# A change to a kernel

A Trainium2 kernel in raw Bass. Each change is traced through the code before it is run; then its result is given, and at the end why.

## The inputs

From the reference program:

~~~python
kernel_name = 'mk_vit_tower_cls_d4_tok_img256_r4_d806f5'
~~~

The reference program's inputs, by name, type and shape:

~~~text
x: float32 [8, 1, 1024, 64]
cls_tok: float32 [1, 1, 64]
L0_tok_d_gamma_batched: float32 [1024, 1024]
L0_tok_Wq: float32 [64, 64]
L0_tok_bq: float32 [64]
L0_tok_Wk: float32 [64, 64]
L0_tok_bk: float32 [64]
L0_tok_Wv: float32 [64, 64]
L0_tok_bv: float32 [64]
L0_tok_Wo: float32 [64, 64]
L0_tok_bo: float32 [64]
L0_tok_prelu_a: float32 []
L0_attn_Wq: float32 [64, 256]
L0_attn_Wkv: float32 [64, 512]
L0_attn_Wout: float32 [256, 64]
L0_attn_bout: float32 [64]
L0_attn_Wg: float32 [64, 256]
L0_attn_bg: float32 [256]
L0_attn_lq1: float32 [16]
L0_attn_lk1: float32 [16]
L0_attn_lq2: float32 [16]
L0_attn_lk2: float32 [16]
L0_attn_ln_gamma: float32 [32]
L0_attn_ln_beta: float32 [32]
L0_ffn_attention_mask: float32 [8, 1, 1, 1024]
L0_ffn_wr: float32 [64, 1]
L0_ffn_br: float32 [1]
L0_ffn_w1: float32 [64, 256]
L0_ffn_b1: float32 [256]
L0_ffn_w2: float32 [256, 64]
L0_ffn_b2: float32 [64]
L1_attn_Wq_comp: float32 [64, 64]
L1_attn_Wkv_comp: float32 [64, 64]
L1_attn_Wqc: float32 [64, 48]
L1_attn_Wqr: float32 [64, 16]
L1_attn_Wkc: float32 [64, 48]
L1_attn_Wkr: float32 [64, 16]
L1_attn_Wv: float32 [64, 64]
L1_ffn_weight: float32 [1, 8, 64, 64]
L1_ffn_proj_w: float32 [8, 64]
L1_ffn_proj_b: float32 [8]
L1_ffn_scale: float32 [1, 1, 64]
L2_attn_qkv_w: float32 [64, 192]
L2_attn_qkv_b: float32 [192]
L2_attn_proj_w: float32 [64, 64]
L2_attn_proj_b: float32 [64]
L2_attn_rpb_table: float32 [127, 8]
L2_ffn_Wg: float32 [64, 8]
L2_ffn_bg: float32 [8]
L2_ffn_W1: float32 [8, 64, 256]
L2_ffn_b1: float32 [8, 256]
L2_ffn_W2: float32 [8, 256, 64]
L2_ffn_b2: float32 [8, 64]
L3_attn_Wq: float32 [64, 64]
L3_attn_Wk: float32 [64, 64]
L3_attn_Wv: float32 [64, 64]
L3_ffn_ln1_w: float32 [64]
L3_ffn_ln2_w: float32 [64]
L3_ffn_wq: float32 [64, 64]
L3_ffn_wk: float32 [32, 64]
L3_ffn_wv: float32 [32, 64]
L3_ffn_wo: float32 [64, 64]
L3_ffn_router_w: float32 [8, 64]
L3_ffn_w1: float32 [8, 170, 64]
L3_ffn_w2: float32 [8, 64, 170]
L3_ffn_w3: float32 [8, 170, 64]
~~~

## The kernel

This version passes the check below. Parts that the changes do not touch are left out, as marked.

~~~python
import math
from contextlib import ExitStack, contextmanager
import concourse.bass as bass
from concourse import mybir
B, T0, D = 8, 1024, 64
T = T0 + 1
PT, NT = 114, 9
TP = PT * NT
NC, CW = 3, 342
TPB = 8
LAMBDA_INIT = 0.8 - 0.6 * math.exp(-0.3)
CAPACITY = T // 2 - 1
# ... lines 13 to 18 left out
def build(nc, A, scratch, out, stop_after=LAST):
# ... lines 20 to 25 left out
        return stack.enter_context(nc.sbuf_tensor(name, shape, dt))
    @contextmanager
    def step(*names):
        used = pool_sems[0:len(names)]
        with nc.Block() as block:
            yield (block, *used)
        nc.all_engine_barrier(sems_to_clear=range(used[0].num, used[-1].num + 1))
    def chain(eng, sem):
        count = [0]
        def link(ins):
            count[0] += 1
            ins.then_inc(sem, 1)
            eng.wait_ge(sem, count[0])
        return link
    with stack:
        PS = stack.enter_context(nc.psum_tensor("PS", [128, 8, 512], fp32))
        ident = sb("ident", [128, 128])
        ident_bf = sb("ident_bf", [128, 128], bf16)
        flip = sb("flip", [PT, PT])
        mask_q = sb("mask_q", [PT, CW], bf16)
        mask_k = sb("mask_k", [PT, CW], bf16)
        mask_cols = sb("mask_cols", [PT, TP])
        mask_diag = sb("mask_diag", [PT, CW])
        earlier = sb("earlier", [PT, 2 * TP], bf16)
        select_o = sb("select_o", [128, 128], bf16)
        fold = sb("fold", [128, D])
        minus_half = sb("minus_half", [PT, NT])
        ones_row = sb("ones_row", [1, PT])
        real_row = sb("real_row", [PT, 1])
        split1 = sb("split1", [24, 1])
        split2 = sb("split2", [24, 1])
        gammaT = sb("gammaT", [128, 8, T0])
        bias_q = sb("bias_q", [PT, 2, 8, RPB])
        bias_k = sb("bias_k", [PT, 2, 8, 128])
        wsign = sb("wsign", [24, 64 * 64], bf16)
        W = {}
        for name, cols in (("tWq", 64), ("tWk", 64), ("tWv", 64), ("tWo", 64), ("aWg", 256), ("wr", 1), ("rWg", 8),
                           ("qkv", 192), ("wproj", 64)):
            W[name] = sb("w_" + name, [65, cols])
        for name, cols in (("aWq", 256), ("aWk", 256), ("aWv", 256), ("cq", 64), ("ckv", 64), ("lq", 64), ("lqs", 64),
                           ("lk", 64), ("lks", 64), ("lv", 64), ("gWq", 64), ("gWk", 64), ("gWv", 64), ("fq", 64),
                           ("fqs", 64), ("fk", 32), ("fks", 32), ("fv", 32), ("fo", 64), ("router", 8)):
            W[name] = sb("w_" + name, [64, cols])
        gate_w = sb("gate_w", [65, 24])
        aWout = sb("aWout", [128, 2, 64])
        aBout = sb("aBout", [1, 64])
        lam_in = sb("lam_in", [PT, 4, 16])
        lam = sb("lam", [PT, 8])
        ln_g = sb("ln_g", [PT, 32])
        ln_b = sb("ln_b", [PT, 32])
        prelu = sb("prelu", [64, 1])
        bscale = sb("bscale", [64, 1])
        rms1 = sb("rms1", [64, 1])
        rms2 = sb("rms2", [64, 1])
        rope = sb("rope", [64, 4, TP])
        wr_b = sb("wr_b", [65, PT])
        h = sb("h", [PT, NT, D])
        xn = sb("xn", [PT, NT, D])
        sq = sb("sq", [PT, NT, D])
        stat = sb("stat", [PT, 4, 72])
        xT = sb("xT", [65, TP])
        FA = sb("FA", [128, 2, TP])
        FB = sb("FB", [128, 2, TP])
        parts = sb("parts", [128, 3, 2 * TP], bf16)
        qk = [(sb("q_pair0", [128, 2, TP], bf16), sb("k_pair0", [128, 2, TP], bf16)),
              tuple(parts[:, s, :].rearrange("p (u n) -> p u n", u=2) for s in (0, 1)),
              tuple(FB[:, s, :].bitcast(bf16).rearrange("p (u n) -> p u n", u=2) for s in (0, 1))]
        vv = sb("vv", [PT, NT, 8 * 33])
        P = sb("P", [128, 4, TP])
        att = sb("att", [PT, NT, 256])
        att_rows = att[:, :, :].rearrange("p t n -> p (t n)")
        q65, k65 = att_rows[0:65, 0:TP], att_rows[0:65, TP:2 * TP]
        gates = sb("gates", [PT, NT, 256])
        tmp = sb("tmp", [PT, NT, 256])
        negmax = sb("negmax", [PT, 2, NT])
        partmax = sb("partmax", [PT, 2 * NT, NC])
        mparts = sb("mparts", [2 * NT, 3, PT], bf16)
        wd = sb("wd", [PT, 8, NT])
        vpair = sb("vpair", [PT, 2, NT, 33])
        stat_rows = sb("stat_rows", [2 * NT, PT])
# ... lines 106 to 112 stand in the diff
        scr_qa, scr_ka, scr_qb, scr_kb, scr_qc, scr_kc, scr_t, scr_w = scratch
        def bcast(ap, n):
            return ap.unsqueeze(2).to_broadcast([ap.shape[0], ap.shape[1], n])
        loads = [(W["tWq"][0:64, :], A["L0_tok_Wq"]), (W["tWq"][64:65, :], A["L0_tok_bq"]),
                 (W["tWk"][0:64, :], A["L0_tok_Wk"]), (W["tWk"][64:65, :], A["L0_tok_bk"]),
                 (W["tWv"][0:64, :], A["L0_tok_Wv"]), (W["tWv"][64:65, :], A["L0_tok_bv"]),
                 (W["tWo"][0:64, :], A["L0_tok_Wo"]), (W["tWo"][64:65, :], A["L0_tok_bo"]),
                 (W["aWq"][:, :], A["L0_attn_Wq"]), (W["aWk"][:, :], A["L0_attn_Wkv"][:, 0:256]),
                 (W["aWv"][:, :], A["L0_attn_Wkv"][:, 256:512]),
                 (W["aWg"][0:64, :], A["L0_attn_Wg"]), (W["aWg"][64:65, :], A["L0_attn_bg"]),
                 (W["wr"][0:64, :], A["L0_ffn_wr"]), (W["wr"][64:65, :], A["L0_ffn_br"]),
                 (W["rWg"][0:64, :], A["L2_ffn_Wg"]), (W["rWg"][64:65, :], A["L2_ffn_bg"]),
                 (W["qkv"][0:64, :], A["L2_attn_qkv_w"]), (W["qkv"][64:65, :], A["L2_attn_qkv_b"]),
                 (W["wproj"][0:64, :], A["L2_attn_proj_w"]), (W["wproj"][64:65, :], A["L2_attn_proj_b"]),
                 (W["cq"][:, :], A["L1_attn_Wq_comp"]), (W["ckv"][:, :], A["L1_attn_Wkv_comp"]),
                 (W["lq"][:, 0:48], A["L1_attn_Wqc"]), (W["lq"][:, 48:64], A["L1_attn_Wqr"]),
                 (W["lqs"][:, 0:48], A["L1_attn_Wqc"]), (W["lqs"][:, 48:64], A["L1_attn_Wqr_swapped"]),
                 (W["lk"][:, 0:48], A["L1_attn_Wkc"]), (W["lk"][:, 48:64], A["L1_attn_Wkr"]),
                 (W["lks"][:, 0:48], A["L1_attn_Wkc"]), (W["lks"][:, 48:64], A["L1_attn_Wkr_swapped"]),
                 (W["lv"][:, :], A["L1_attn_Wv"]),
                 (W["gWq"][:, :], A["L3_attn_WqT"]), (W["gWk"][:, :], A["L3_attn_WkT"]), (W["gWv"][:, :], A["L3_attn_WvT"]),
                 (W["fq"][:, :], A["L3_ffn_wqT"]), (W["fqs"][:, :], A["L3_ffn_wqT_rotated"]),
                 (W["fk"][:, :], A["L3_ffn_wkT"]), (W["fks"][:, :], A["L3_ffn_wkT_rotated"]),
                 (W["fv"][:, :], A["L3_ffn_wvT"]), (W["fo"][:, :], A["L3_ffn_woT"]), (W["router"][:, :], A["L3_ffn_routerT"]),
                 (aWout[:, :, :], A["L0_attn_Wout"].rearrange("(g p) n -> p g n", p=128)), (aBout[:, :], A["L0_attn_bout"]),
                 (ln_g[:, :], A["L0_attn_ln_gamma"].to_broadcast([PT, 32])),
                 (ln_b[:, :], A["L0_attn_ln_beta"].to_broadcast([PT, 32])),
                 (prelu[:, :], A["L0_tok_prelu_a"].to_broadcast([64, 1])),
                 (bscale[:, :], A["L1_ffn_scale"]), (rms1[:, :], A["L3_ffn_ln1_w"]), (rms2[:, :], A["L3_ffn_ln2_w"]),
                 (rope[:, :, :], A["rope"])]
        loads += [(lam_in[:, n, :], A["L0_attn_" + v].to_broadcast([PT, 16])) for n, v in enumerate(("lq1", "lk1", "lq2", "lk2"))]
        for part in range(3):
            loads += [(gate_w[0:64, 8 * part:8 * part + 8], A["L1_ffn_proj_wT"]), (gate_w[64:65, 8 * part:8 * part + 8], A["L1_ffn_proj_b"])]
        with step("weights_loaded", "zeroed", "made") as (block, weights_loaded, zeroed, made):
            @block.sync
            def _(sp):
                for dst, src in loads:
                    sp.dma_start(dst, src).then_inc(weights_loaded, 16)
                sp.wait_ge(weights_loaded, 16 * len(loads))
            @block.gpsimd
            def _(pool):
                cleared = [(t, 0.0) for t in (ident, ident_bf, flip, mask_q, mask_k, mask_diag, mask_cols, select_o)]
                cleared += [(t, 1.0) for t in (earlier, real_row, split1, split2, ones_row)] + [(minus_half, -0.5)]
                clear = chain(pool, zeroed)
                for t, value in cleared:
                    clear(nc.gpsimd.memset(t[tuple(slice(None) for _ in t.shape)], value))
                clear(nc.gpsimd.memset(xT[64:65, :], 1.0))
                link = chain(pool, made)
                def where(ap, compare, fill, base, pattern, channel):
                    link(nc.gpsimd.affine_select(out=ap, in_=ap, compare_op=compare, fill=fill, base=base,
                                                 pattern=pattern, channel_multiplier=channel))
                for m in (ident, ident_bf):
                    where(m[:, :], ALU.not_equal, 1.0, 0, [[-1, 128]], 1)
                where(flip[:, :], ALU.not_equal, 1.0, 1 - PT, [[1, PT]], 1)
                where(mask_q[:, :], ALU.is_ge, NEG, 0, [[-1, CW]], 1)
                where(mask_k[:, :], ALU.is_ge, NEG, PT - CW, [[1, CW]], -1)
                where(mask_cols[:, :], ALU.is_gt, -1e10, 0, [[-1, TP]], 1)
                where(mask_cols[:, T:TP], ALU.is_gt, NEG, -1, [[-1, 1]], 0)
                where(mask_diag[:, :], ALU.is_gt, -1e10, 0, [[-1, CW]], 1)
                where(mask_diag[:, :], ALU.is_gt, NEG, PT, [[-1, CW]], 0)
                where(earlier[:, :], ALU.is_gt, 0.0, TP, [[-1, 2 * TP]], 1)
                where(real_row[:, :], ALU.is_gt, 0.0, PT - 1, [[0, 1]], -1)
                where(split1[:, :], ALU.is_ge, 0.0, -8, [[0, 1]], 1)
                where(split2[:, :], ALU.is_ge, 0.0, -16, [[0, 1]], 1)
                link(nc.gpsimd.memset(select_o[0:64, 62:63], 1.0))
                link(nc.gpsimd.memset(select_o[64:128, 63:64], 1.0))
        with step("made", "raised", "loaded", "stored") as (block, made, raised, loaded, stored):
            table = FA[0:8, 0, 0:384]
            flipped = FA[0:8, 1, 0:384]
            raw = FB[0:8, 0, 0:2 * RPB + 1]
            @block.sync
            def _(sp):
                sp.dma_start(raw[:, 0:RPB], A["rpbT"]).then_inc(loaded, 16)
                sp.dma_start(raw[:, RPB:2 * RPB], A["rpbT_flipped"]).then_inc(loaded, 16)
                sp.wait_ge(made, 11)
                sp.dma_start(scr_t[0], table).then_inc(stored, 16)
                sp.dma_start(scr_t[1], flipped).then_inc(stored, 16)
                sp.wait_ge(stored, 32)
            @block.vector
            def _(dve):
# ... lines 193 to 213 left out
        with step("loaded", "split") as (block, loaded, split):
            whole = FB[0:24, :, :].rearrange("p a n -> p (a n)")
# ... lines 216 to 229 left out
            def _(dve):
                dve.wait_ge(loaded, 16 * (12 + 32))
                link = chain(dve, split)
                for q, buf in enumerate((P[0:24, 0, 0:1024], FA[0:24, 0, 0:1024], P[0:24, 1, 0:1024], FA[0:24, 1, 0:1024])):
                    dst = wsign[:, 1024 * q:1024 * q + 1024]
                    work = FB[0:24, 0, 0:1024]
# ... lines 236 to 275 left out
        def token_banks(width, terms, consume):
            per = min(512 // width, NT)
            def unit(t0, t1):
                def fill(bank):
                    for t in range(t0, t1):
                        pairs = terms(t)
                        for n, (lhsT, rhs) in enumerate(pairs):
                            last = nc.tensor.matmul(bank[0:PT, width * (t - t0):width * (t - t0 + 1)], lhsT, rhs, start=(n == 0), stop=(n == len(pairs) - 1))
                    return last
                return fill, lambda bank: consume(t0, t1, bank[0:PT, 0:width * (t1 - t0)].rearrange("p (t n) -> p t n", n=width))
# ... lines 286 to 301 left out
        def token_products(width, terms, consume, on="vector"):
            with step("product", "consumed") as (block, product, consumed):
                through_banks(block, product, consumed, token_banks(width, terms, consume), on)
        def tile(ap, t):
            return ap[:, PT * t:PT * t + PT]
        def chunk(ap, c):
            return ap[:, CW * c:CW * c + CW]
        def normalise(src, dst, layer, eps):
            with step("linked", "variance", "rstd") as (block, linked, variance, rstd):
                @block.vector
                def _(dve):
                    link = chain(dve, linked)
                    base = src
                    if layer:
                        link(nc.vector.reduce_sum(stat[:, 0, 0:NT], src, AX.X))
                        link(nc.vector.tensor_scalar_mul(stat[:, 1, 0:NT], stat[:, 0, 0:NT], -1.0 / D))
                        link(nc.vector.tensor_tensor(dst, src, bcast(stat[:, 1, 0:NT], D), ALU.add))
                        base = dst
                    link(nc.vector.tensor_tensor(sq[:, :, :], base, base, ALU.mult))
                    link(nc.vector.reduce_sum(stat[:, 2, 0:NT], sq[:, :, :], AX.X))
                    nc.vector.tensor_scalar(stat[:, 3, 0:NT], stat[:, 2, 0:NT], 1.0 / D, eps, ALU.mult, ALU.add).then_inc(variance, 1)
                    dve.wait_ge(rstd, 1)
                    link(nc.vector.tensor_tensor(dst, base, bcast(stat[:, 0, 0:NT], D), ALU.mult))
                @block.gpsimd
                def _(pool):
                    pool.wait_ge(variance, 1)
                    nc.gpsimd.tensor_tensor(stat[:, 0, 0:NT], stat[:, 3, 0:NT], minus_half[:, :], ALU.pow).then_inc(rstd, 1)
        def to_features(src, rows, dst, pad=True, scale=None):
            with step("transposed", "copied") as (block, transposed, copied):
                @block.tensor
                def _(pe):
                    for g, s in enumerate(src):
                        for t in range(NT):
                            last = nc.tensor.transpose(PS[0:rows, 3 * g + t // 3, PT * (t % 3):PT * (t % 3) + PT], s[:, t, :],
                                                       ident[0:PT, 0:PT])
                            if t % 3 == 2:
                                last.then_inc(transposed, 1)
                @block.vector
                def _(dve):
                    for g, d in enumerate(dst):
                        for c in range(NC):
                            dve.wait_ge(transposed, 3 * g + c + 1)
                            if scale is None:
                                nc.vector.tensor_copy(chunk(d, c), PS[0:rows, 3 * g + c, 0:CW]).then_inc(copied, 1)
                            else:
                                nc.vector.tensor_scalar_mul(chunk(d, c), PS[0:rows, 3 * g + c, 0:CW], scale).then_inc(copied, 1)
                    if pad:
                        dve.wait_ge(copied, 3 * len(dst))
                        for d in dst:
                            nc.vector.tensor_copy(d[:, T:TP], d[:, 0:1]).then_inc(copied, 1)
        def add_to_h(t0, t1, tiles):
            return nc.vector.tensor_tensor(h[:, t0:t1, :], h[:, t0:t1, :], tiles, ALU.add)
        def copy_chunk(dst, rows):
            return lambda g, c, bank: nc.scalar.activation(chunk(dst[g], c), bank[0:rows, :], ACT.Copy)
        def store_stacked(x, rows, groups, scr, splits, scale=1.0, beside=()):
            flat = x[0:rows, 0:groups, :].rearrange("p g n -> p (g n)")
            P1, P2, P3 = (parts[0:rows, s, 0:groups * TP] for s in range(3))
            with step("linked", "stored", "product", "consumed") as (block, linked, stored, product, consumed):
                if beside:
                    through_banks(block, product, consumed, beside, "scalar")
                @block.vector
                def _(dve):
                    link = chain(dve, linked)
                    if scale != 1.0:
                        link(nc.vector.tensor_scalar_mul(flat, flat, scale))
                    link(nc.vector.tensor_copy(P1, flat))
                    link(nc.vector.tensor_tensor(flat, flat, P1, ALU.subtract))
                    link(nc.vector.tensor_copy(P2, flat))
                    link(nc.vector.tensor_tensor(P3, flat, P2, ALU.subtract))
                @block.sync
                def _(sp):
                    count = 0
                    for slot, part in sorted(enumerate(splits), key=lambda sp_: sp_[1]):
                        sp.wait_ge(linked, (0, 1, 3, 4)[part + 1] + (scale != 1.0))
                        for g in range(groups):
                            sp.dma_start(scr.rearrange("h r s n -> (h r) s n")[rows * g:rows * g + rows, slot, :],
                                         parts[0:rows, part, TP * g:TP * g + TP]).then_inc(stored, 16)
                            count += 1
                    sp.wait_ge(stored, 16 * count)
        def attention_step(K, causal, bias, width, shared, maxima_of, values_of, before, load_next, combine):
            units_a = [(u, t, c) for u in range(2) for t in range(NT) for c in range(t // 3 + 1 if causal else NC)] if maxima_of else []
# ... lines 383 to 388 stand in the diff
                return sum(g[0] <= j for g in groups)
            def ring(j, u, c):
                first = (j % 2 * 2 + u) * TP + CW * c
                return P[0:PT, :, :].rearrange("p a n -> p (a n)")[:, first:first + CW]
            def place(u):
                return 64 * u
            with step("scores_a", "taken", "scores_b", "raised", "summed", "copied", "max_ready", "max_transposed", "max_split",
                      "max_stored", "out_transposed", "linked", "combined", "values_ready", "next_loaded") as (
                    block, scores_a, taken, scores_b, raised, summed, copied, max_ready, max_transposed, max_split,
                    max_stored, out_transposed, linked, combined, values_ready, next_loaded):
                @block.sync
                def _(sp):
                    if load_next:
                        load_next(sp, next_loaded)
                        sp.wait_ge(next_loaded, 16 * 4)
                    if maxima_of:
                        q = maxima_of[0]
                        sp.wait_ge(max_split, 1)
                        for u in range(2):
                            for part in range(3):
                                sp.dma_start(q[K + part:K + part + 1, u, :].rearrange("o (t n) -> o t n", n=PT),
                                             mparts[NT * u:NT * u + NT, part, :]).then_inc(max_stored, 16)
                        sp.wait_ge(max_stored, 16 * 6)
                @block.gpsimd
                def _(pool):
                    if values_of:
                        v, i = values_of[3:5]
                        for u in range(1 if shared else 2):
                            nc.gpsimd.tensor_copy(vpair[:, u, :, 0:width], v(i, u)).then_inc(values_ready, 1)
                @block.tensor
                def _(pe):
                    def query_major(n):
                        u, t, c = units_a[n]
                        q, k, heads = maxima_of[0:3]
                        if n >= BANKS_A:
                            pe.wait_ge(taken, n - BANKS_A + 1)
                        o = PS[0:PT, BANKS_B + n % BANKS_A, :]
                        masked = causal and c == t // 3
                        biased = bias and t < 2 and c == 2
                        last = nc.tensor.matmul(o[:, 0:CW], tile(q[0:K, u], t), chunk(k[0:K, u], c), start=True, stop=not (masked or biased))
                        if masked:
                            r = PT * (t % 3)
                            last = nc.tensor.matmul(o[:, r:CW], ident_bf[0:PT, 0:PT], mask_q[:, 0:CW - r], start=False, stop=True)
                        if biased:
                            k0 = RPB0 - 2 * CW
                            last = nc.tensor.matmul(o[:, k0:k0 + RPB], flip[:, :], bias_q[:, t, heads[u], :], start=False, stop=True)
                        last.then_inc(scores_a, 1)
                    def key_major(n):
                        j, c, u = units_b[n]
                        q, k, heads, v, i = values_of
                        if n >= BANKS_B:
                            pe.wait_ge(raised, n - BANKS_B + 1)
                        o = PS[0:PT, n % BANKS_B, :]
                        masked = causal and c == j // 3
                        biased = bias and j >= 7 and c == 0
                        last = nc.tensor.matmul(o[:, 0:CW], tile(k[0:K + 3, u], j), chunk(q[0:K + 3, u], c), start=True, stop=not (masked or biased))
                        if masked:
                            r = PT * (j % 3)
                            last = nc.tensor.matmul(o[:, 0:r + PT], ident_bf[0:PT, 0:PT], mask_k[:, CW - PT - r:CW], start=False, stop=True)
                        if biased:
                            last = nc.tensor.matmul(o[:, 0:128], flip[:, :], bias_k[:, j - 7, heads[u], :], start=False, stop=True)
                        last.then_inc(scores_b, 1)
                    def weigh(g):
                        if g == 0:
                            pe.wait_ge(values_ready, 1 if shared else 2)
                            if before is not None:
                                pe.wait_ge(combined, 2)
                        j, c, _ = groups[g]
                        pe.wait_ge(raised, 2 * g + 2)
                        for u in range(2):
                            p0 = place(u)
                            last = nc.tensor.matmul(PS[p0:p0 + width, 5 + c, 0:CW], vpair[:, 0 if shared else u, j, 0:width], ring(j, u, c),
                                                    start=(j == 0), stop=(j == (3 * c + 2 if causal else NT - 1)))
                        last.then_inc(summed, 1)
                    def transpose_sums():
                        for t in range(NT):
                            last = nc.tensor.transpose(PS[0:PT, 5 + t // 3, 97 * (t % 3):97 * (t % 3) + 97], tile(sums, t), ident[0:97, 0:97])
                        last.then_inc(out_transposed, 1)
                    def transpose_maxima():
                        pe.wait_ge(max_ready, 1)
                        nc.tensor.transpose(PS[0:2 * NT, 3, 0:PT], negmax[:, :, :].rearrange("p u t -> p (u t)"), ident[0:PT, 0:PT]).then_inc(max_transposed, 1)
                    a = g = 0
                    if not maxima_of and not values_of:
                        transpose_sums()
                    for n in range(len(units_b)):
                        key_major(n)
                        while a < min(len(units_a), (n + 1) * AHEAD // 4):
                            query_major(a)
                            a += 1
                        if n == 1 and before is not None:
# ... lines 479 to 485 stand in the diff
                        weigh(g)
                    if not values_of:
                        for a in range(a, len(units_a)):
                            query_major(a)
                        if maxima_of:
                            transpose_maxima()
                def copy_sums(eng, u):
                    whole = sums[64 * u:64 * u + width]
                    for c in range(NC):
                        eng.wait_ge(summed, max(n for n, g in enumerate(groups) if g[1] == c) + 1)
                        dst, src = chunk(whole, c), PS[place(u):place(u) + width, 5 + c, 0:CW]
                        (nc.scalar.activation(dst, src, ACT.Copy) if u == 0 else nc.vector.tensor_copy(dst, src)).then_inc(copied, 1)
                @block.scalar
                def _(act):
                    for n, (j, c, u) in enumerate(units_b):
                        act.wait_ge(scores_b, n + 1)
                        if j >= 2:
                            act.wait_ge(summed, summed_before(j - 2))
                        nc.scalar.activation(ring(j, u, c), PS[0:PT, n % BANKS_B, 0:CW], ACT.Exp).then_inc(raised, 1)
                    if values_of:
                        copy_sums(act, 0)
                @block.vector
                def _(dve):
                    link, read = chain(dve, linked), chain(dve, combined)
                    def combine_before(u):
                        if u == 0:
                            dve.wait_ge(out_transposed, 1)
                        combine(link, read, before[-1], u, PS[0:PT, 5:8, 0:3 * 97].rearrange("p a (b n) -> p a b n", n=97)[:, :, :, 64 * u:64 * u + width])
                    after = {2: 0, 5: 1} if units_a else {}
                    if before is not None and not units_a:
                        combine_before(0)
                        combine_before(1)
                    for n, (u, t, c) in enumerate(units_a):
                        dve.wait_ge(scores_a, n + 1)
                        nc.vector.tensor_reduce(partmax[:, NT * u + t, c:c + 1], PS[0:PT, BANKS_B + n % BANKS_A, 0:CW], AX.X, ALU.max).then_inc(taken, 1)
                        if before is not None and n in after:
                            combine_before(after[n])
                    if maxima_of:
                        dve.wait_ge(taken, len(units_a))
                        nc.vector.tensor_reduce(negmax[:, :, :].rearrange("p u t -> p (u t)"), partmax[:, :, :], AX.X, ALU.max, negate=True).then_inc(max_ready, 1)
                        dve.wait_ge(max_transposed, 1)
                        rows = PS[0:2 * NT, 3, 0:PT]
                        p1, p2, p3 = (mparts[:, s, :] for s in range(3))
                        rest = stat_rows[:, :]
                        link(nc.vector.tensor_copy(p1, rows))
                        link(nc.vector.tensor_tensor(rest, rows, p1, ALU.subtract))
                        link(nc.vector.tensor_copy(p2, rest))
                        nc.vector.tensor_tensor(p3, rest, p2, ALU.subtract).then_inc(max_split, 1)
                    if values_of:
                        copy_sums(dve, 1)
        sums = FA[0:97, 0, :]
        def stacked_attention(nh, d, scr_q, scr_k, shared_keys, width, shared_values, causal, bias, combine):
            K = 6 * d
            pairs = nh // 2
            def v_of(i, u):
                n = nh // 2 if shared_values else nh
                heads = vv[:, :, 0:n * width].rearrange("p t (h n) -> p h t n", n=width)
                return heads[:, i if shared_values else i * 2 + u]
            def load(sp, i, turn, sem):
                q, k = qk[turn % 3]
                for u in range(2):
                    sp.dma_start(q[0:K, u, :], scr_q.rearrange("h r s n -> h (r s) n")[i * 2 + u]).then_inc(sem, 16)
                    sp.dma_start(k[0:K, u, :], scr_k.rearrange("h r s n -> h (r s) n")[i if shared_keys else i * 2 + u]).then_inc(sem, 16)
            with step("ones_written", "cleared", "loaded") as (block, ones_written, cleared, loaded):
                base = K // 32 * 32
                @block.gpsimd
                def _(pool):
                    nc.gpsimd.memset(qk[1][1][base:base + 32, :, :], 1.0).then_inc(cleared, 1)
                @block.vector
                def _(dve):
                    nc.vector.memset(qk[0][1][base:base + 32, :, :], 1.0).then_inc(ones_written, 1)
                    nc.vector.memset(qk[2][1][base:base + 32, :, :], 1.0).then_inc(cleared, 1)
                    nc.vector.memset(FA[0:97, 0, :], 0.0).then_inc(cleared, 1)
                    nc.vector.memset(partmax[:, :, :], NEG).then_inc(cleared, 1)
                @block.sync
                def _(sp):
                    sp.wait_ge(ones_written, 1)
                    load(sp, 0, 0, loaded)
                    sp.wait_ge(loaded, 16 * 4)
            def run(place, i=None, following=None):
                looped = i is not None
                if not looped:
                    i, following = place, place + 2
                def side(n):
                    if looped or 0 <= i + n < pairs:
                        return (*qk[(place + n) % 3], [(i + n) * 2, (i + n) * 2 + 1], v_of, i + n)
                loads = looped or following < pairs
                attention_step(K, causal, bias, width, shared_values, side(1), side(0), side(-1),
                               (lambda sp, sem: load(sp, following, place + 2, sem)) if loads else None, combine)
            run(-1)
            run(0)
            turns = 2 if pairs == 8 else 0
            if turns:
                with nc.Fori(0, turns) as turn:
                    run(1, turn * 3 + 1, turn * 3 + 3)
                    run(2, turn * 3 + 2, turn * 3 + 4)
                    run(3, turn * 3 + 3, turn * 2 + 5)
            for i in range(1 + 3 * turns, pairs + 1):
                run(i)
        def nine(ap):
            return ap.rearrange("p (a b) n -> p a b n", b=3) if len(ap.shape) == 3 else ap.rearrange("p (a b) -> p a b", b=3)
        def over(ap, n):
            return ap.unsqueeze(3).to_broadcast([*ap.shape, n])
        def mask_pad_values(ap):
            with step("masked") as (block, masked):
                @block.vector
                def _(dve):
                    nc.vector.tensor_scalar_mul(ap, ap, real_row[:, :]).then_inc(masked, 1)
        def set_ones(ap):
            with step("set") as (block, done):
                @block.gpsimd
                def _(pool):
                    nc.gpsimd.memset(ap, 1.0).then_inc(done, 1)
        def experts(count, hidden, func, w1_of, b1_of, w3_of, w2_of, b2_all):
            F = hidden // 2
            K = 65 if b1_of else 64
            n_loads = 3 + bool(b1_of) + bool(w3_of)
            gate_rows = gates[:, :, :].rearrange("p t n -> p (t n)")
# ... lines 604 to 610 stand in the diff
                row = scr_w[e:e + 1, :] if isinstance(e, int) else scr_w.rearrange("e (o n) -> e o n", o=1)[e]
                sp.dma_start(wa[0:64, 0, 0:hidden], w1_of(e)).then_inc(sem, 16)
                sp.dma_start(wb[0:F, :, :], w2_of(e)).then_inc(sem, 16)
                sp.dma_start(routing[turn % 2][0:F, :], row.to_broadcast([F, TP])).then_inc(sem, 16)
                if b1_of:
                    sp.dma_start(wa[64:65, 0, 0:hidden], b1_of(e)).then_inc(sem, 16)
                if w3_of:
                    sp.dma_start(wa[0:64, 1, 0:hidden], w3_of(e)).then_inc(sem, 16)
            with step("transposed", "copied", "stored", "loaded") as (block, transposed, copied, stored, loaded):
                @block.tensor
                def _(pe):
                    nc.tensor.transpose(PS[0:count * NT, 0, 0:PT], wd[:, 0:count, :].rearrange("p e t -> p (e t)"), ident[0:PT, 0:PT]).then_inc(transposed, 1)
                @block.vector
                def _(dve):
                    dve.wait_ge(transposed, 1)
                    nc.vector.tensor_copy(wd_rows[0:count * NT, :], PS[0:count * NT, 0, 0:PT]).then_inc(copied, 1)
                @block.sync
                def _(sp):
                    sp.wait_ge(copied, 1)
                    sp.dma_start(shares.rearrange("e (t n) -> (e t) n", n=PT), wd_rows[0:count * NT, :]).then_inc(stored, 16)
                    sp.wait_ge(stored, 16)
                    load(sp, 0, 0, loaded)
                    if b2_all is not None:
                        sp.dma_start(wdT, shares).then_inc(loaded, 16)
                        sp.dma_start(b2[0:count, :], b2_all).then_inc(loaded, 16)
                    sp.wait_ge(loaded, 16 * (n_loads + 2 * (b2_all is not None)))
            def expert(turn, is_first, is_last, following):
                wa, wb, shares_row = first[turn % 2], second[turn % 2], routing[turn % 2]
                units = [(c, j) for c in range(NC) for j in range(2)]
                per = 2 if w3_of else 1
                SLOTS = 4 // per
                with step("loaded", "hidden_ready", "activated", "shared", "weighted", "output") as (
                        block, loaded, hidden_ready, activated, shared, weighted, output):
                    @block.sync
                    def _(sp):
                        if following is not None:
                            load(sp, following, turn + 1, loaded)
                            sp.wait_ge(loaded, 16 * n_loads)
                    @block.tensor
                    def _(pe):
                        def add_up(c):
                            pe.wait_ge(weighted, 2 * c + 2)
                            for j in range(2):
                                last = nc.tensor.matmul(PS[64 * j:64 * j + D, 5 + c, 0:CW], wb[0:F, j, :], chunk(FA[0:F, j], c), start=is_first,
                                                        stop=is_last, skip_group_check=True)
                            if is_first and b2_all is not None:
                                last = nc.tensor.matmul(PS[0:D, 5 + c, 0:CW], b2[0:count, :], chunk(wdT, c), start=False, stop=is_last,
                                                        skip_group_check=True)
                            last.then_inc(output, 1)
                        for n, (c, j) in enumerate(units):
                            if n >= SLOTS:
                                pe.wait_ge(activated, n - SLOTS + 1)
                                if w3_of:
                                    pe.wait_ge(shared, n - SLOTS + 1)
                            bank = n % SLOTS * per
                            last = nc.tensor.matmul(PS[0:F, bank, 0:CW], wa[0:K, 0, F * j:F * j + F], chunk(xT[0:K], c), start=True, stop=True)
                            if w3_of:
                                last = nc.tensor.matmul(PS[0:F, bank + 1, 0:CW], wa[0:64, 1, F * j:F * j + F], chunk(xT[0:64], c), start=True, stop=True)
                            last.then_inc(hidden_ready, 1)
                            if n in (3, 5):
                                add_up(n // 2 - 1)
                        add_up(NC - 1)
                    @block.scalar
                    def _(act):
                        for n, (c, j) in enumerate(units):
                            act.wait_ge(hidden_ready, n + 1)
                            nc.scalar.activation(chunk(FA[0:F, j], c), PS[0:F, n % SLOTS * per, 0:CW], func).then_inc(activated, 1)
                    @block.vector
                    def _(dve):
                        for n, (c, j) in enumerate(units):
                            share = chunk(shares_row[0:F], c)
                            if w3_of:
                                dve.wait_ge(hidden_ready, n + 1)
                                share = chunk(FB[0:F, 1], n % NC)
                                nc.vector.tensor_tensor(share, PS[0:F, n % SLOTS * per + 1, 0:CW], chunk(shares_row[0:F], c), ALU.mult).then_inc(shared, 1)
                                dve.wait_ge(shared, n + 1)
                            dve.wait_ge(activated, n + 1)
                            nc.vector.tensor_tensor(chunk(FA[0:F, j], c), chunk(FA[0:F, j], c), share, ALU.mult).then_inc(weighted, 1)
            expert(0, True, count == 1, 1 if count > 1 else None)
            if count > 1:
                with nc.Fori(0, count // 2 - 1) as two:
# ... lines 692 to 738 left out
        def tokeniser(b):
            hT = FB[0:64, 1, :]
# ... lines 741 to 839 left out
        def differential_attention():
# ... lines 841 to 852 left out
            store_stacked(FA, 128, 2, scr_qa, SPLITS_Q, scale=0.25, beside=project("aWk", FB) + to_values)
            store_stacked(FB, 128, 2, scr_ka, SPLITS_K, beside=to_gates)
            mask_pad_values(vv[:, NT - 1, :])
            def combine(link, read, i, u, O):
                rec, half = nine(stat[:, u, 0:NT]), nine(tmp[:, :, 32 * u:32 * u + 32])
# ... lines 858 to 861 left out
                if u:
                    link(nc.vector.tensor_tensor(att[:, :, :].rearrange("p t (i n) -> p i t n", n=32)[:, i], tmp[:, :, 0:32], tmp[:, :, 32:64], ALU.add))
            stacked_attention(16, 16, scr_qa, scr_ka, False, 33, True, False, False, combine)
            with step("linked", "variance", "deviation") as (block, linked, variance, deviation):
                a3 = att[:, :, :].rearrange("p t (h n) -> p (t h) n", n=32)
                t3 = tmp[:, :, :].rearrange("p t (h n) -> p (t h) n", n=32)
# ... lines 868 to 920 left out
        def rotate(dst, main, swapped, rows, table, x, scale=1.0):
            def consume(g, c, bank):
                return nc.vector.tensor_tensor(chunk((dst, FB[0:rows, 1])[g], c), bank[0:rows, :],
                                               rope[0:rows, table + g, CW * c:CW * c + CW], ALU.mult)
            feature_products(2, lambda g, c: [((main, swapped)[g], chunk(x, c))], consume)
            with step("linked") as (block, linked):
                @block.vector
                def _(dve):
                    link = chain(dve, linked)
                    link(nc.vector.tensor_tensor(dst, dst, FB[0:rows, 1, :], ALU.add))
# ... lines 931 to 1021 left out
        def binary_experts():
# ... lines 1023 to 1033 left out
            with step("mixed", "signed", "multiplied", "summed", "scaled") as (block, mixed, signed, multiplied, summed, scaled):
                SLOTS = 4
                sg, pr = FA, FB
                sgb = FA[:, :, :].bitcast(bf16).rearrange("p a n -> p (a n)")
                prb = FB[:, :, :].bitcast(bf16).rearrange("p a n -> p (a n)")
# ... lines 1039 to 1072 left out
        def relative_attention():
            normed()
            feature_products(2, lambda g, c: [(W["qkv"][:, 64 * g:64 * g + 64], chunk(xT, c))],
                             copy_chunk([FA[0:64, 0, :], FB[0:64, 0, :]], 64), on="scalar")
# ... lines 1077 to 1079 left out
            store_stacked(FB, 64, 1, scr_kb, SPLITS_K, beside=token_banks(64, lambda t: [(tile(xT, t), W["qkv"][:, 128:192])],
# ... lines 1081 to 1157 left out
        def grouped_block():
            normalise(h[:, :, :], xn[:, :, :], True, 1e-5)
            normalise(xn[:, :, :], tmp[:, :, 0:64], False, 1e-6)
            to_features([tmp[:, :, 0:64]], 64, [xT[0:64, :]], scale=rms1[:, :])
# ... lines 1162 to 1182 left out
            normalise(xn[:, :, :], tmp[:, :, 0:64], False, 1e-6)
            to_features([tmp[:, :, 0:64]], 64, [xT[0:64, :]], scale=rms2[:, :])
# ... lines 1185 to 1200 left out
def diagonal(scr, which, head, first, width):
    base = scr[which, head]
    return bass.AP(base.tensor, base.offset + first - (PT - 1), [[1, PT], [1, width]])
# ... lines 1204 to 1270 left out
~~~

## The check

Each version is built for the chip and then run in the instruction-level simulator with its race detector on. The run must end, and the outputs must be finite and agree with the reference within bounds. A version can fail by a data race, a semaphore race, a deadlock, NaN or inf, wrong values, a read of memory that it has not written, or a refusal by the build. The simulator fills memory that was never written with NaN and refuses most reads of bytes that still belong to an earlier tile. The race detector takes semaphore waits and drains, with what follows from them, as order. Queue order serves between TensorE's matmuls and transposes, except in the row-tile case below; on another engine it does not order a compute instruction's write after an earlier compute instruction's read, whatever the distance. It also counts as data races, when nothing orders them, two engines on one PSUM bank and 32-partition quadrant, reads included; two matmuls from different row tiles of one tiling mode into one bank and quadrant; and two Pool instructions in which different Q7 cores both read or both write the same 16 partitions, the cores being counted from each operand's start partition. A wait on an engine's compute instruction covers its earlier compute instructions. Most reads of SBUF or PSUM bytes last written under another tensor's name are refused, padding included.

## Change 1, to the kernel above

~~~diff
--- before.py
+++ after.py
@@ -106,7 +106,7 @@
         w1 = sb("w1", [65, 2, 256])
         w2 = sb("w2", [128, 2, D])
         b2 = sb("b2", [8, D])
-        stat_rows8 = tmp[0:8 * NT, 0, 0:PT]
+        routing_rows = tmp[0:8 * NT, 0, 0:PT]
         lg = sb("lg", [PT, 5, NT, 8])
         cmp8 = tmp[:, :, 0:64].rearrange("p t (a b) -> p t a b", b=8)
         x_tok = FB[:, 0, 0:8 * D].rearrange("p (t d) -> p t d", d=D)
@@ -383,6 +383,7 @@
             units_b = [(j, c, u) for j in range(NT) for c in range(j // 3 if causal else 0, NC) for u in range(2)] if values_of else []
             groups = units_b[::2]
             BANKS_B, BANKS_A = 2, 3
+            BATCH = 2 if causal or width > 32 else 4
             AHEAD = 5
             LAG = 3
             def summed_before(j):
@@ -479,7 +480,7 @@
                             transpose_sums()
                         if maxima_of and n == min(4 * len(units_a) // AHEAD + 3, len(units_b) - 1):
                             transpose_maxima()
-                        while 2 * g + 2 + LAG <= n:
+                        while n % BATCH == BATCH - 1 and 2 * g + 2 + LAG <= n:
                             weigh(g)
                             g += 1
                     for g in range(g, len(groups)):
@@ -604,7 +605,7 @@
             first = (w1, gate_rows[0:65, 0:512].rearrange("p (a n) -> p a n", a=2))
             second = (w2, P[:, 2, 0:2 * D].rearrange("p (g n) -> p g n", g=2))
             routing = (P[:, 0, :], P[:, 1, :])
-            wd_rows, wdT = stat_rows8, FB[0:count, 0, :]
+            wd_rows, wdT = routing_rows, FB[0:count, 0, :]
             shares = scr_w[0:count, :]
             def load(sp, e, turn, sem):
                 wa, wb = first[turn % 2], second[turn % 2]
~~~

### Trace

1. Hunks in order.
 - Line 109: the view `tmp[0:8 * NT, 0, 0:PT]` is renamed from `stat_rows8` to `routing_rows`; same bytes of `tmp`, no new tensor.
 - Line 386: a Python integer `BATCH`, 2 if causal or `width > 32`, else 4.
 - Line 483: the PE loop that issues `weigh(g)` now also needs `n % BATCH == BATCH - 1`. This touches the issue order of matmuls into PSUM banks 5-7, the reads of the ring in `P` and of `vpair`, and the timing of `summed`.
 - Line 608: `wd_rows` takes the renamed view.

2. Rename. `wd_rows` is written by `tensor_copy(wd_rows[0:count * NT, :], PS[...])` before the sync engine reads it behind `copied`. The underlying tensor name is still `tmp`, so no bytes change owner. Every printed use is renamed; uses in omitted lines cannot be seen, and the verdict does not rest on them.

3. BATCH = 2 (differential attention with width 33, and any causal call). Does it move anything? The old condition `2 * g + 2 + LAG <= n` first holds at n = 2g+5, which is odd. At even n, 2g+5 <= n is the same as 2g+5 <= n-1, already served. With BATCH 2 the gate is n odd: weigh(0) at 5, weigh(1) at 7, weigh(g) at 2g+5. The issue order is identical to the old one.

4. BATCH = 4 (non-causal, width at most 32). `units_b` has 9·3·2 = 54 entries, `groups` 27. Gates are n = 3, 7, 11, ..., 51. At 3 nothing (5 > 3). At 7: g = 0, 1. At 11: g = 2, 3. At 27: g = 10, 11. At 51: g = 22, 23. The final `for g in range(g, len(groups))` issues 24, 25, 26. Each group is issued once, in order, so `start=(j == 0)` and `stop` stay on the same matmuls.

5. Can the delay deadlock with ScalarE? It has `act.wait_ge(summed, summed_before(j - 2))`, while PE has `pe.wait_ge(raised, n - BANKS_B + 1)`. Non-causally, `summed_before(j-2)` is 3(j-1), first demanded at unit 6j. PE blocks on that unit's exp only at key_major(6j+2), which waits for raised 6j+1. So weigh(3j-4) must be issued by the end of n = 6j+1; it becomes eligible at 2(3j-4)+5 = 6j-3.
 - j=2: unit 12 needs summed 3; g=2 eligible at 9, issued at 11; limit 13.
 - j=3: needs 6; g=5 eligible and issued at 15; limit 19.
 - j=4: needs 9; g=8 eligible at 21, issued at 23; limit 25.
 - j=5: needs 12; g=11 issued at 27; limit 31.
 - j=6: needs 15; g=14 issued at 35; limit 37.
 - j=7: needs 18; g=17 issued at 39; limit 43.
 - j=8: needs 21; g=20 eligible at 45, issued at 47; limit 49.
 Every row clears its limit.

6. Do the weighs themselves block? weigh(g) waits `raised` 2g+2 <= n-3, and key_major(n) already waited for n-1. weigh(0), now at n = 7, needs `combined` 2: VectorE's second combine follows units_a[5], issued by n = 4 since (4+1)·5//4 = 6, and `transpose_sums` went out at n = 1. With no units_a, the combines come first on VectorE and need only `out_transposed`. `values_ready` comes from Pool with no wait.

7. Does the maxima transpose meet the delay? With 54 units_a it falls at n = min(46, 53) = 46; the last query_major goes at n = 43. `max_ready` needs VectorE's reductions, which never wait for `summed` before that point. No cycle arises.

8. Ring reuse: exp for j overwrites slot j % 2 only after `summed` counts all groups of j-2, so weighing later merely delays the exp. Reads of the ring follow `raised`. Order holds both ways.

9. PSUM: weighs hit banks 5-7, key-major banks 0-1, query-major 2-4. VectorE's combine reads of 5-7 precede weigh(0) through `combined`. `copy_sums` waits 25, 26, 27 for c = 0, 1, 2, the last writer of each bank; the Trainium skill's PSUM page says matmuls complete in program order, and these waits cover the earlier `transpose_sums` read of `sums`. No bank is shared by a writer and an unordered reader.

10. Weighing: the riskiest point is the delayed `summed` for j = 4, 6, 8, where two units of slack remain before key_major(6j+2) blocks; the issue at n = 6j-1 closes it. The other configurations keep the old order and the rename is neutral. The forecast is a pass.

Verdict before the run: it passes the check (chance of passing: 95 in 100).

### Result

The version passed the check.

## Why change 1 passed

A near version deadlocked:

~~~text
DeadlockException: Deadlock detected!
simulate(): machine quiescent with 42 timeline(s) still parked — deadlock:
  core 0 I-12493: parked on SemWait { wait: SyncWait { sync_type: semaphore, id: 103, ant_name: Some("step_3"), wait_mode: sem_ge_imm, wait_value: Some(33), wait_reg: None }, receive_overhead_ns: 29 }
  core 0 I-12598: parked on SemWait { wait: SyncWait { sync_type: semaphore, id: 104, ant_name: Some("step_4"), wait_mode: sem_ge_imm, wait_value: Some(15), wait_reg: None }, receive_overhead_ns: 8 }
[cut]
~~~

From that version to this one:

~~~diff
--- before.py
+++ after.py
@@ -384,5 +384,5 @@
             groups = units_b[::2]
             BANKS_B, BANKS_A = 2, 3
-            BATCH = 4 if width <= 32 else 2
+            BATCH = 2 if causal or width > 32 else 4
             AHEAD = 5
             LAG = 3
~~~

The riskiest place is a causal call with width at most 32. ScalarE does `act.wait_ge(summed, summed_before(j - 2))`, while PE's `pe.wait_ge(raised, n - BANKS_B + 1)` holds back PE's later `weigh` issues. Causally there are 36 units and 18 groups.

The near version's `BATCH = 4 if width <= 32 else 2` gives such a call 4. Its last gate before the stall is n = 31, where `2 * g + 2 + LAG <= n` admits g = 0 to 13, so `summed` reaches 14. Unit 32 (j = 7) needs `summed_before(5)` = 15, and PE stops at n = 34 needing `raised` 33. The message parks exactly those waits: "step_3" at 33 and "step_4" at 15, likely `raised` and `summed`, the fourth and fifth names of the step. A non-causal call would want 15 only at unit 36, so the values fit only the causal list.

`BATCH = 2 if causal or width > 32 else 4` makes n = 33 a gate: group 14 is issued there and `summed` reaches 15 before n = 34. Groups become eligible only at odd n, so BATCH 2 keeps the earlier order. The deciding rule is in the code's own waits. A simulator pass settles nothing about the chip.

The trace in hindsight. Step 3 decided the causal case, by showing that the gate at odd n repeats the old issue order; step 5's table closed the non-causal case, and all its rows recount correctly. Step 10 lists "j = 4, 6, 8" for two units of slack, and j = 2 (issued 11, limit 13) has the same. The trace never ran the causal list, where BATCH 4 stalls at 14 of 15. Steps 6 and 9 lean on increments of `combined` that lie in left-out lines of `combine`; the pass settles that doubt for the simulator.

To carry over. When a change delays a consumer's issue into batches, check for each unit list (causal and full) that the groups issued by the last gate before the producer queue blocks reach the count the other engine waits for.
